# Mamba selective scan gated by a block-quantised feed-forward branch

A Trainium2 kernel in raw Bass, and a series of changes to it. Each change is traced through the code, then its result is given.

The kernel hand-writes one program per engine and orders them only with counting semaphores; here B = 4, NH = 2, TB = 4 and NS = 16. After normalisation, projections, convolution and the quantised feed-forward matmuls, each batch runs NS scan units, each split into NH halves. For a unit, the tensor engine broadcasts a B row into BB_BANK (spread_b) and a C row into one of two CB_BANK banks (spread_c), and the scalar engine copies BB_BANK into the bsb ring (b_copy) and writes the decay exponentials to PSUM. GpSimd forms dbu, the vector engine scans into hb and multiplies by C into the hc ring, and the tensor engine sums hc into Y_BANK with add_up. Remaining feed-forward work of batches 2 and 3 (BACK_STEPS) is interleaved with the units of batch 0 through O_BANK.

## The inputs

The reference program's inputs, by name, type and shape:

~~~text
L0_attn_x: float32 [4, 512, 128]
L0_attn_W_in: float32 [128, 512]
L0_attn_conv_w: float32 [256, 1, 4]
L0_attn_conv_b: float32 [256]
L0_attn_W_x: float32 [256, 32]
L0_attn_W_dt: float32 [256, 256]
L0_attn_b_dt: float32 [256]
L0_attn_A_log: float32 [16]
L0_attn_D: float32 [256]
L0_attn_W_out: float32 [256, 128]
L0_ffn_w_fc: float32 [512, 128]
L0_ffn_b_fc: float32 [512]
L0_ffn_w_proj: float32 [128, 512]
L0_ffn_b_proj: float32 [128]
~~~

## The kernel

This version passes the check below.

~~~python
import concourse.bass as bass
from concourse import mybir
from contextlib import ExitStack
def mamba_gated_ffn_kernel(
    nc: bass.Bass,
    x: bass.AP,
    W_in: bass.AP,
    conv_w: bass.AP,
    conv_b: bass.AP,
    W_x: bass.AP,
    W_dt: bass.AP,
    b_dt: bass.AP,
    A_log: bass.AP,
    D: bass.AP,
    W_out: bass.AP,
    w_fc: bass.AP,
    b_fc: bass.AP,
    w_proj: bass.AP,
    b_proj: bass.AP,
    out: bass.AP,
):
    f32 = mybir.dt.float32
    i32 = mybir.dt.int32
    bf16 = mybir.dt.bfloat16
    ALU = mybir.AluOpType
    ACT = mybir.ActivationFunctionType
    AXX = mybir.AxisListType.X
    P = 128
    B, S, DM = x.shape
    DI = W_dt.shape[0]
    NH = DI // P
    NS = A_log.shape[0]
    TAPS = conv_w.shape[2]
    PAD = TAPS - 1
    HID = w_fc.shape[0]
    KC = HID // P
    TB = S // P
    NB = B * TB
    QB = 32
    M_BITS = 3
    MAGIC = 1.5 * 2.0 ** (23 - M_BITS)
    EXP_MASK = 0x7F800000
    SIGN_OFF = 0x7FFFFFFF
    TINY = 2.0 ** -126
    EPS = 1e-5
    SPLIT = 3
    R = 2 * NS
    x_v = x.rearrange("b (k p) m -> b p k m", p=P)
    out_v = out.rearrange("b (k p) m -> b p k m", p=P)
    ctx = ExitStack()
    with ctx:
        def sb(name, shape, dt=f32):
            return ctx.enter_context(nc.sbuf_tensor(name, shape, dt))
        def sem(name):
            return ctx.enter_context(nc.semaphore(name))
        win = sb("win", [P, 2 * DI])
        wk = sb("wk", [P, TAPS, DI])
        taps = sb("taps", [P, NH, TAPS])
        cb = sb("cb", [P, NH])
        wx3 = sb("wx3", [P, NH, SPLIT, R])
        wdt = sb("wdt", [P, NH, DI])
        bdt = sb("bdt", [P, NH])
        alog = sb("alog", [P, NS])
        aexp = sb("aexp", [P, NS])
        aneg = sb("aneg", [P, NS])
        dskip = sb("dskip", [P, NH])
        diagd = sb("diagd", [P, NH, P])
        wout = sb("wout", [P, NH, DM])
        wfc = sb("wfc", [P, KC, DM])
        wpj = sb("wpj", [P, HID])
        wam = sb("wam", [P, 2 * HID // QB])
        wmg = sb("wmg", [P, 2 * HID // QB])
        wq = sb("wq", [P, 2, HID], bf16)
        wqT = sb("wqT", [P, 2, HID], bf16)
        bias = sb("bias", [SPLIT, HID + DM])
        bhi = sb("bhi", [SPLIT, 2, HID + DM], bf16)
        bres = sb("bres", [SPLIT, 2, HID + DM])
        later = sb("later", [SPLIT, 2])
        bsp = sb("bsp", [SPLIT, HID + DM], bf16)
        ones3 = sb("ones3", [SPLIT, P], bf16)
        ident = sb("ident", [P, P])
        identb = sb("identb", [P, P], bf16)
        sel = sb("sel", [SPLIT * R, R, P], bf16)
        xt = sb("xt", [P, NB, DM])
        xn = sb("xn", [P, NB, DM])
        stat = sb("stat", [P, NB, 6])
        mv = sb("mv", [P, NB, 2])
        std = sb("std", [P, NB])
        rstd = sb("rstd", [P, NB])
        eps = sb("eps", [P, 2])
        xam = sb("xam", [P, NB * DM // QB])
        xmg = sb("xmg", [P, NB * DM // QB])
        xqs = sb("xqs", [P, 2, NB, DM], bf16)
        xq, xqT = xqs[:, 0, :, :], xqs[:, 1, :, :]
        xnT = sb("xnT", [P, B * (PAD + S)])
        xnTb = xnT[:, :].rearrange("p (b s) -> p b s", b=B)
        xc = sb("xc", [P, NH, B, S])
        sz = sb("sz", [P, NH, B, S])
        dts = sb("dts", [P, NH, B, S])
        spv = sb("spv", [P, NH, B, S])
        dtu = spv
        bct = sb("bct", [2 * R, S])
        parts = sb("parts", [SPLIT * R, B, S], bf16)
        hf = sb("hf", [P, 2, TB, HID])
        ham = sb("ham", [P, 2, TB * HID // QB])
        hmg = sb("hmg", [P, 2, TB * HID // QB])
        hq = sb("hq", [P, 2, TB, HID], bf16)
        hqT = sb("hqT", [P, TB, KC, P], bf16)
        g = xn
        cw = hq[:, 0, :, :].rearrange("p a c -> p (a c)").bitcast(f32)
        wtmp = hqT[:, :, :, :].rearrange("p a c t -> p (a c t)").bitcast(f32)
        RB, RH, RC = 4, 2, 4
        bsb = sb("bsb", [P, RB, S])
        dbu = sb("dbu", [P, RB, NH * S])
        hb = xnT[:, 0:RH * NH * S].rearrange("p (r s) -> p r s", r=RH)
        hc = hf[:, :, :, :].rearrange("p a t m -> p (a t m)").rearrange("p (r s) -> p r s", r=RC)
        xin = dbu[:, :, :].rearrange("p r s -> p (r s)")[:, 0:(B - 1) * NH * (PAD + S)].rearrange(
            "p (b h s) -> p b h s", b=B - 1, h=NH)
        yg = sb("yg", [P, NH, S])
        ps = ctx.enter_context(nc.psum_tensor("ps", [P, 8, S], f32))
        ld_x = [sem(f"ld_x{b}") for b in range(B)]
        ld_in = sem("ld_in")
        ld_w = sem("ld_w")
        s_id = sem("s_id")
        s_ident = sem("s_ident")
        s_sel = sem("s_sel")
        s_wk = sem("s_wk")
        s_wm = sem("s_wm")
        s_hm = sem("s_hm")
        s_dtu = sem("s_dtu")
        s_dbu = sem("s_dbu")
        s_v = sem("s_v")
        s_var = sem("s_var")
        s_xn = sem("s_xn")
        s_xmg = sem("s_xmg")
        s_xq = sem("s_xq")
        s_wmg = sem("s_wmg")
        s_wq = sem("s_wq")
        s_bsp = sem("s_bsp")
        s_aneg = sem("s_aneg")
        s_diag = sem("s_diag")
        s_pad = sem("s_pad")
        s_conv = sem("s_conv")
        s_parts = sem("s_parts")
        s_abs = sem("s_abs")
        s_dt = sem("s_dt")
        s_hmg = sem("s_hmg")
        s_hq = sem("s_hq")
        s_scan = sem("s_scan")
        s_hc = sem("s_hc")
        s_yfree = sem("s_yfree")
        s_og = sem("s_og")
        s_res = sem("s_res")
        s_std = sem("s_std")
        s_tev = sem("s_tev")
        s_u = sem("s_u")
        s_mev = sem("s_mev")
        s_vev = sem("s_vev")
        s_hi = sem("s_hi")
        s_gev = sem("s_gev")
        s_g = sem("s_g")
        s_aexp = sem("s_aexp")
        s_spe = sem("s_spe")
        s_ln = sem("s_ln")
        s_bsb = sem("s_bsb")
        s_da = sem("s_da")
        s_tps = sem("s_tps")
        s_mps = sem("s_mps")
        s_vps = sem("s_vps")
        s_bcps = sem("s_bcps")
        s_gps = sem("s_gps")
        s_bps = sem("s_bps")
        s_cps = sem("s_cps")
        s_sum = sem("s_sum")
        s_ops = sem("s_ops")
        s_out = sem("s_out")
        T_BANK, M_BANK, BC_BANK, V_BANK, G_BANK = (0, 1), (2, 3, 4), (5, 1, 5, 4), (6, 7), 0
        DA_BANK, BB_BANK, CB_BANK, Y_BANK, O_BANK = 0, 3, (4, 5), 6, 2
        CREDIT_SCAN, CREDIT_B, CREDIT_SUM = NH * RB, RB, NH * RC
        CREDIT_DA = CREDIT_SCAN - NH + 1
        LEAD, LEAD_COPY = 6, 2
        GATE_AT, PROJ_AT, FINAL_AT = 1, 3, 9
        SKIP_AT = 9
        SILU_AT, STEPS_AT = 15, 13
        BACK_AT = 0
        BACK_LAG = 4
        T_W, T_XQ = B, B + 2
        M_STEPS = ["in0", "in1", "in2", "in3", "fc0", "fc1", "fc2", "fc3"]
        V_STEPS = ["dt0", "dt1", "dt2", "hq0", "dt3", "hq1", "hq2", "hq3"]
        BACK = 2
        BACK_STEPS = [(b, j) for b in range(BACK, B) for j in range(NH + 1)]
        M_SLOTS, V_SLOTS = 2 * NH, NH
        assert M_SLOTS == TB and V_SLOTS == TB * KC // 8
        def in_part(b, i):
            return (i + NH) % M_SLOTS if b == 0 else i
        def m_slot(step, j):
            return M_SLOTS * M_STEPS.index(step) + j
        def v_slot(step, j):
            return V_SLOTS * V_STEPS.index(step) + j
        def conv_done(b, k, j):
            return ((b - 1) * TAPS + k) * NH + j + 1
        def back_step(n):
            k, off = divmod(n - BACK_AT, 2)
            return BACK_STEPS[k] if off == 0 and 0 <= k < len(BACK_STEPS) else None
        def tbank(i):
            return ps[:, T_BANK[i % 2], :]
        def mbank(i):
            return ps[:, M_BANK[i % 3], :]
        def vbank(i):
            return ps[:, V_BANK[i % 2], :]
        def flat(ap):
            return ap.rearrange("p a c -> p (a c)")
        def blocks(ap):
            return ap.rearrange("p (a c) -> p a c", c=QB)
        def spread(ap):
            return ap.unsqueeze(2).broadcast_to([ap.shape[0], ap.shape[1], QB])
        block = ctx.enter_context(nc.Block())
        IN_LOADS = [
            (win[:, :], W_in),
            (cw, conv_w.rearrange("d o k -> o (d k)").broadcast_to([P, DI * TAPS])),
            (cb[:, :], conv_b.rearrange("(h p) -> p h", p=P)),
            (taps[:, :, :], conv_w.rearrange("(h p) o k -> p h (o k)", p=P)),
        ]
        W_LOADS = [
            (wfc[:, :, :], w_fc.rearrange("(c p) k -> p c k", p=P)),
            (wpj[:, :], w_proj),
            (bias[:, 0:HID], b_fc.unsqueeze(0).broadcast_to([SPLIT, HID])),
            (bias[:, HID:HID + DM], b_proj.unsqueeze(0).broadcast_to([SPLIT, DM])),
            (wdt[:, :, :], W_dt.rearrange("(h p) n -> p h n", p=P)),
            (bdt[:, :], b_dt.rearrange("(h p) -> p h", p=P)),
            (alog[:, :], A_log.unsqueeze(0).broadcast_to([P, NS])),
            (dskip[:, :], D.rearrange("(h p) -> p h", p=P)),
            (wout[:, :, :], W_out.rearrange("(h p) n -> p h n", p=P)),
        ] + [(wx3[:, :, k, :], W_x.rearrange("(h p) n -> p h n", p=P)) for k in range(SPLIT)]
        IN_LOADED, LOADED = 16 * len(IN_LOADS), 16 * len(W_LOADS)
        @block.sync
        def _(sp):
            with nc.allow_non_contiguous_dma(reason="per-channel vectors, one element per partition"):
                sp.dma_start(xt[:, 0:TB, :], x_v[0]).then_inc(ld_x[0], 16)
                for dst, src in IN_LOADS:
                    sp.dma_start(dst, src).then_inc(ld_in, 16)
                for b in range(1, B):
                    sp.dma_start(xt[:, b * TB:(b + 1) * TB, :], x_v[b]).then_inc(ld_x[b], 16)
                for dst, src in W_LOADS:
                    sp.dma_start(dst, src).then_inc(ld_w, 16)
            for b in range(B):
                sp.wait_ge(s_res, b + 1)
                sp.dma_start(out_v[b], xt[:, b * TB:(b + 1) * TB, :]).then_inc(s_out, 16)
            sp.wait_ge(s_out, 16 * B)
        @block.gpsimd
        def _(pool):
            pool.memset(ident[:, :], 0.0).then_inc(s_id, 1)
            pool.memset(ones3[:, :], 1.0).then_inc(s_id, 1)
            pool.wait_ge(s_id, 1)
            pool.affine_select(out=ident[:, :], in_=ident[:, :], compare_op=ALU.not_equal, fill=1.0, base=0,
                               pattern=[[-1, P]], channel_multiplier=1).then_inc(s_ident, 1)
            pool.wait_ge(s_ident, 1)
            pool.tensor_copy(identb[:, :], ident[:, :]).then_inc(s_ident, 1)
            pool.wait_ge(ld_in, IN_LOADED)
            pool.tensor_tensor(wk[:, :, :], win[:, 0:DI].unsqueeze(1).broadcast_to([P, TAPS, DI]),
                               cw.rearrange("p (d k) -> p k d", k=TAPS), ALU.mult).then_inc(s_wk, 1)
            pool.wait_ge(s_wmg, 1)
            pool.tensor_tensor(blocks(wtmp[:, 0:HID]), blocks(flat(wfc[:, :, :])), spread(wmg[:, 0:HID // QB]),
                               ALU.add).then_inc(s_wm, 1)
            pool.tensor_tensor(blocks(wtmp[:, HID:2 * HID]), blocks(wpj[:, :]), spread(wmg[:, HID // QB:]),
                               ALU.add).then_inc(s_wm, 1)
            pool.memset(sel[:, :, :], 0.0).then_inc(s_id, 1)
            pool.wait_ge(s_id, 3)
            for k in range(SPLIT):
                pool.affine_select(out=sel[:, :, :], in_=sel[:, :, :], compare_op=ALU.not_equal, fill=1.0,
                                   base=-R * k, pattern=[[-1, R], [0, P]], channel_multiplier=1).then_inc(s_sel, 1)
                pool.wait_ge(s_sel, k + 1)
            for b in range(B):
                pool.wait_ge(s_hmg, b + 1)
                pool.tensor_tensor(blocks(flat(hf[:, b % 2, :, :])), blocks(flat(hf[:, b % 2, :, :])), spread(hmg[:, b % 2, :]),
                                   ALU.add).then_inc(s_hm, 1)
                if b == 0:
                    pool.wait_ge(s_wk, 1)
                if b >= 2:
                    pool.wait_ge(s_vps, v_slot(f"hq{b - 2}", V_SLOTS - 1) + 1)
                pool.wait_ge(s_hm, b + 1)
                pool.tensor_tensor(blocks(flat(hq[:, b % 2, :, :])), blocks(flat(hf[:, b % 2, :, :])),
                                   spread(hmg[:, b % 2, :]), ALU.subtract).then_inc(s_hq, 1)
            def dbu_unit(b, n, unit, ready):
                pool.wait_ge(s_dtu, ready)
                pool.wait_ge(s_bsb, unit)
                pool.tensor_tensor(dbu[:, n % RB, :].rearrange("p (h s) -> p h s", h=NH), dtu[:, :, b, :],
                                   bsb[:, n % RB, :].unsqueeze(1).broadcast_to([P, NH, S]),
                                   ALU.mult).then_inc(s_dbu, 1)
            for n in range(NS):
                dbu_unit(0, n, n + 1, 1)
            with pool.Fori(1, B) as b:
                for n in range(NS):
                    dbu_unit(b, n, pool.snap(pool.to_reg(b * NS + (n + 1))), B)
        @block.scalar
        def _(act):
            act.wait_ge(s_pad, 2)
            act.activation(eps[:, 1:2], eps[:, 0:1], ACT.Sqrt).then_inc(s_std, 1)
            def deviation(b):
                act.wait_ge(s_var, b + 1)
                act.activation(std[:, b * TB:(b + 1) * TB], mv[:, b * TB:(b + 1) * TB, 1], ACT.Sqrt,
                               bias=eps[:, 0:1]).then_inc(s_std, 1)
            def t_out(i, dst, src):
                act.wait_ge(s_tps, i + 1)
                act.activation(dst, src, ACT.Copy).then_inc(s_tev, 1)
            def x_out(b):
                t_out(b, xnTb[:, b, PAD:PAD + S], tbank(b))
            def silus(b):
                for at in range(2 * NH):
                    i, j = m_slot(f"in{b}", at), in_part(b, at)
                    act.wait_ge(s_mps, i + 1)
                    if j < NH and b >= 1:
                        act.activation(xin[:, b - 1, j, PAD:PAD + S], mbank(i), ACT.Copy).then_inc(s_mev, 1)
                    elif j < NH:
                        act.activation(xc[:, j, b, :], mbank(i), ACT.Silu, bias=cb[:, j:j + 1]).then_inc(s_mev, 1)
                    else:
                        act.activation(sz[:, j - NH, b, :], mbank(i), ACT.Silu).then_inc(s_mev, 1)
            def conv_silu(b):
                for j in range(NH):
                    act.wait_ge(s_conv, conv_done(b, TAPS - 1, j))
                    act.activation(xc[:, j, b, :], xc[:, j, b, :], ACT.Silu, bias=cb[:, j:j + 1]).then_inc(s_u, 1)
            def gelus(b):
                if b >= 2:
                    act.wait_ge(s_hq, b - 1)
                for j in range(TB):
                    i = m_slot(f"fc{b}", j)
                    act.wait_ge(s_mps, i + 1)
                    act.activation(hf[:, b % 2, j, :], mbank(i), ACT.Gelu).then_inc(s_mev, 1)
            def hq_out(b, j):
                i = v_slot(f"hq{b}", j)
                src = vbank(i) if b < BACK else ps[:, O_BANK, :]
                act.wait_ge(s_vps, i + 1)
                act.activation(hqT[:, 2 * j:2 * j + 2, :, :],
                               src.bitcast(bf16).rearrange("p (a c t) -> p a c t", a=2, c=KC),
                               ACT.Copy).then_inc(s_vev, 1)
            def g_out(b):
                act.wait_ge(s_gps, b + 1)
                act.activation(g[:, b * TB:(b + 1) * TB, :],
                               ps[:, G_BANK if b < BACK else O_BANK, :].rearrange("p (a c) -> p a c", c=DM),
                               ACT.Copy).then_inc(s_gev, 1)
            def bc_out(b):
                act.wait_ge(s_bcps, b + 1)
                act.activation(parts[:, b, :], ps[0:SPLIT * R, BC_BANK[b], :], ACT.Copy).then_inc(s_hi, 1)
            def dt_out(b):
                for j in range(NH):
                    i = v_slot(f"dt{b}", j)
                    act.wait_ge(s_vps, i + 1)
                    act.activation(spv[:, j, b, :], vbank(i), ACT.Identity, bias=bdt[:, j:j + 1]).then_inc(s_vev, 1)
            def sp_exp(b):
                act.wait_ge(s_abs, b + 1)
                act.activation(dts[:, :, b, :], dts[:, :, b, :], ACT.Exp, scale=-1.0).then_inc(s_spe, 1)
            def sp_ln(b):
                act.wait_ge(s_spe, b + 1)
                act.activation(dts[:, :, b, :], dts[:, :, b, :], ACT.Ln, bias=1.0).then_inc(s_ln, 1)
            def silu_ffn():
                act.wait_ge(s_gev, B)
                act.activation(g[:, :, :], g[:, :, :], ACT.Silu).then_inc(s_g, 1)
            def b_copy(unit, n):
                act.wait_ge(s_bps, unit + 1)
                act.activation(bsb[:, n % RB, :], ps[:, BB_BANK, :], ACT.Copy).then_inc(s_bsb, 1)
            deviation(0)
            x_out(0)
            deviation(1)
            x_out(1)
            deviation(2)
            deviation(3)
            act.wait_ge(ld_in, IN_LOADED)
            silus(0)
            x_out(2)
            silus(1)
            x_out(3)
            silus(2)
            silus(3)
            for k in range(2):
                t_out(T_W + k, wqT[:, k, :], tbank(T_W + k).bitcast(bf16)[:, 0:HID])
            for b in range(B):
                t_out(T_XQ + b, xqT[:, b * TB:(b + 1) * TB, :],
                      tbank(T_XQ + b).bitcast(bf16)[:, 0:S].rearrange("p (a c) -> p a c", c=P))
            conv_silu(1)
            gelus(0)
            gelus(1)
            act.wait_ge(ld_w, LOADED)
            dt_out(0)
            bc_out(0)
            conv_silu(2)
            conv_silu(3)
            dt_out(1)
            gelus(2)
            dt_out(2)
            gelus(3)
            for j in range(V_SLOTS):
                hq_out(0, j)
            bc_out(1)
            dt_out(3)
            act.activation(aexp[:, :], alog[:, :], ACT.Exp).then_inc(s_aexp, 1)
            sp_exp(0)
            g_out(0)
            sp_exp(1)
            sp_exp(2)
            for j in range(V_SLOTS):
                hq_out(1, j)
            sp_exp(3)
            sp_ln(0)
            bc_out(2)
            g_out(1)
            sp_ln(1)
            b_copy(0, 0)
            sp_ln(2)
            bc_out(3)
            b_copy(1, 1)
            sp_ln(3)
            def batch(b, last, reg):
                for n in range(NS):
                    ahead = n + LEAD_COPY
                    if not (reg or last) and back_step(n - BACK_LAG):
                        batch_of, j = back_step(n - BACK_LAG)
                        if j < V_SLOTS:
                            hq_out(batch_of, j)
                        else:
                            g_out(batch_of)
                    if n == SILU_AT and not (reg or last):
                        silu_ffn()
                    if ahead < NS or not last:
                        b_copy(b * NS + ahead, ahead)
                    for j in range(NH):
                        seen = b * (NH * NS) + (NH * n + j + CREDIT_DA)
                        if reg:
                            seen = act.snap(act.to_reg(seen))
                        act.wait_ge(s_aneg, 1)
                        act.wait_ge(s_scan, seen)
                        act.activation(ps[:, DA_BANK + j, 1:S], dts[:, j, b, 1:S], ACT.Exp,
                                       scale=aneg[:, n:n + 1]).then_inc(s_da, 1)
            act.wait_ge(s_dt, 1)
            batch(0, False, False)
            act.wait_ge(s_dt, B)
            with act.Fori(1, B - 1) as b:
                batch(b, False, True)
            batch(B - 1, True, False)
        @block.vector
        def _(v):
            chain = [0]
            def link(ins):
                chain[0] += 1
                ins.then_inc(s_v, 1)
            def linked():
                v.wait_ge(s_v, chain[0])
            v.memset(xnTb[:, :, 0:PAD], 0.0).then_inc(s_pad, 1)
            v.memset(xin[:, :, :, 0:PAD], 0.0)
            v.memset(eps[:, 0:1], EPS).then_inc(s_pad, 1)
            def stats(b):
                v.wait_ge(ld_x[b], 16)
                for k in range(b * TB, (b + 1) * TB):
                    link(v.bn_stats(stat[:, k, :], xt[:, k, :]))
                linked()
                for k in range(b * TB, (b + 1) * TB):
                    last = v.bn_aggr(mv[:, k, :], stat[:, k, :])
                last.then_inc(s_var, 1)
            def normalise(b):
                v.wait_ge(s_std, b + 2)
                link(v.reciprocal(rstd[:, b * TB:(b + 1) * TB], std[:, b * TB:(b + 1) * TB]))
                v.wait_ge(s_var, b + 1)
                linked()
                for k in range(b * TB, (b + 1) * TB):
                    v.tensor_scalar(xn[:, k, :], xt[:, k, :], mv[:, k, 0:1], rstd[:, k:k + 1],
                                    ALU.subtract, ALU.mult).then_inc(s_xn, 1)
            for b in range(B):
                stats(b)
                normalise(b)
            def exponent(am, mg, done):
                link(v.tensor_scalar(am.bitcast(i32), am.bitcast(i32), EXP_MASK, None, ALU.bitwise_and))
                linked()
                v.tensor_scalar(mg, am, TINY, MAGIC, ALU.max, ALU.mult).then_inc(done, 1)
            v.wait_ge(ld_w, LOADED)
            link(v.tensor_reduce(wam[:, 0:HID // QB], blocks(flat(wfc[:, :, :])), AXX, ALU.max,
                                 apply_absolute_value=True))
            link(v.tensor_reduce(wam[:, HID // QB:], blocks(wpj[:, :]), AXX, ALU.max, apply_absolute_value=True))
            linked()
            exponent(wam[:, :], wmg[:, :], s_wmg)
            v.wait_ge(s_xn, NB)
            link(v.tensor_reduce(xam[:, :], blocks(flat(xn[:, :, :])), AXX, ALU.max, apply_absolute_value=True))
            linked()
            exponent(xam[:, :], xmg[:, :], s_xmg)
            v.wait_ge(s_xmg, 1)
            link(v.tensor_tensor(blocks(flat(hf[:, 0, :, :])), blocks(flat(xn[:, :, :])), spread(xmg[:, :]), ALU.add))
            linked()
            v.tensor_tensor(blocks(flat(xq)), blocks(flat(hf[:, 0, :, :])), spread(xmg[:, :]), ALU.subtract).then_inc(s_xq, 1)
            v.wait_ge(s_wm, 2)
            v.wait_ge(s_wmg, 1)
            for k in range(2):
                v.tensor_tensor(blocks(wq[:, k, :]), blocks(wtmp[:, k * HID:(k + 1) * HID]),
                                spread(wmg[:, k * (HID // QB):(k + 1) * (HID // QB)]),
                                ALU.subtract).then_inc(s_wq, 1)
            v.wait_ge(s_ident, 1)
            link(v.tensor_scalar(later[:, 0:1], ident[0:SPLIT, 0:1], 1.0, None, ALU.subtract))
            link(v.tensor_scalar(later[:, 1:2], ident[0:SPLIT, 2:3], -1.0, None, ALU.mult))
            res = bias
            for k in range(SPLIT - 1):
                link(v.tensor_copy(bhi[:, k, :], res[:, :] if k == 0 else res))
                linked()
                link(v.scalar_tensor_tensor(bres[:, k, :], bhi[:, k, :], later[:, k:k + 1],
                                            res[:, :] if k == 0 else res, ALU.mult, ALU.add))
                linked()
                res = bres[:, k, :]
            v.tensor_copy(bsp[:, :], res).then_inc(s_bsp, 1)
            def conv(b):
                for k in range(TAPS):
                    for j in range(NH):
                        src = xin[:, b - 1, j, k:k + S]
                        if k == 0:
                            v.wait_ge(s_mev, m_slot(f"in{b}", j) + 1)
                            ins = v.tensor_scalar(xc[:, j, b, :], src, taps[:, j, 0:1], None, ALU.mult)
                        else:
                            v.wait_ge(s_conv, conv_done(b, k - 1, j))
                            ins = v.scalar_tensor_tensor(xc[:, j, b, :], src, taps[:, j, k:k + 1], xc[:, j, b, :],
                                                         ALU.mult, ALU.add)
                        ins.then_inc(s_conv, 1)
            for k in range(NH):
                diag = v.tensor_scalar(diagd[:, k, :], ident[:, :], dskip[:, k:k + 1], None, ALU.mult)
            diag.then_inc(s_diag, 1)
            def hidden_exponents(b):
                v.wait_ge(s_mev, m_slot(f"fc{b}", TB - 1) + 1)
                link(v.tensor_reduce(ham[:, b % 2, :], blocks(flat(hf[:, b % 2, :, :])), AXX, ALU.max,
                                     apply_absolute_value=True))
                if b >= 2:
                    v.wait_ge(s_hq, b - 1)
                linked()
                exponent(ham[:, b % 2, :], hmg[:, b % 2, :], s_hmg)
            def split(b):
                v.wait_ge(s_hi, b + 1)
                link(v.tensor_tensor(bct[:, :], ps[0:2 * R, BC_BANK[b], :], parts[0:2 * R, b, :], ALU.subtract))
                linked()
                link(v.tensor_copy(parts[0:2 * R, b, :], bct[:, :]))
                linked()
                link(v.tensor_tensor(bct[0:R, :], bct[0:R, :], parts[0:R, b, :], ALU.subtract))
                linked()
                v.tensor_copy(parts[0:R, b, :], bct[0:R, :]).then_inc(s_parts, 1)
            def magnitude(b):
                v.wait_ge(s_vev, v_slot(f"dt{b}", NH - 1) + 1)
                v.tensor_scalar(dts[:, :, b, :].bitcast(i32), spv[:, :, b, :].bitcast(i32), SIGN_OFF, None,
                                ALU.bitwise_and).then_inc(s_abs, 1)
            def time_steps(b):
                v.wait_ge(s_ln, b + 1)
                v.scalar_tensor_tensor(dts[:, :, b, :], spv[:, :, b, :], 0.0, dts[:, :, b, :],
                                       ALU.max, ALU.add).then_inc(s_dt, 1)
                v.wait_ge(s_dt, b + 1)
                v.tensor_tensor(dtu[:, :, b, :], dts[:, :, b, :], xc[:, :, b, :], ALU.mult).then_inc(s_dtu, 1)
            conv(1)
            conv(2)
            hidden_exponents(0)
            conv(3)
            hidden_exponents(1)
            magnitude(0)
            split(0)
            magnitude(1)
            hidden_exponents(2)
            magnitude(2)
            hidden_exponents(3)
            v.wait_ge(s_parts, 1)
            split(1)
            magnitude(3)
            v.wait_ge(s_aexp, 1)
            v.tensor_scalar(aneg[:, :], aexp[:, :], -1.0, None, ALU.mult).then_inc(s_aneg, 1)
            time_steps(0)
            v.wait_ge(s_parts, 2)
            split(2)
            v.wait_ge(s_gev, BACK)
            v.wait_ge(s_parts, 2)
            v.memset(ps[:, DA_BANK:DA_BANK + NH, 0:1], 0.0).then_inc(s_scan, CREDIT_SCAN)
            v.memset(yg[:, 0, 0:1], 0.0).then_inc(s_dbu, CREDIT_B)
            v.memset(yg[:, 0, 1:2], 0.0).then_inc(s_yfree, NH)
            v.memset(yg[:, 0, 2:3], 0.0).then_inc(s_sum, CREDIT_SUM)
            v.wait_ge(s_parts, B - 1)
            split(B - 1)
            v.wait_ge(s_mev, M_SLOTS * len(M_STEPS))
            def scan(b, n, j):
                if j == 0:
                    v.wait_ge(s_dbu, b * NS + n + 1 + CREDIT_B)
                v.wait_ge(s_da, b * (NH * NS) + NH * n + j + 1)
                v.tensor_tensor_scan(hb[:, n % RH, j * S:(j + 1) * S], ps[:, DA_BANK + j, :],
                                     dbu[:, n % RB, j * S:(j + 1) * S],
                                     0.0, ALU.mult, ALU.add).then_inc(s_scan, 1)
            def product(b, n):
                v.wait_ge(s_cps, b * NS + n + 1)
                v.wait_ge(s_scan, b * (NH * NS) + NH * (n + 1) + CREDIT_SCAN)
                v.wait_ge(s_sum, b * (NH * NS) + NH * (n + 1))
                v.tensor_tensor(hc[:, n % RC, :].rearrange("p (h s) -> p h s", h=NH),
                                hb[:, n % RH, :].rearrange("p (h s) -> p h s", h=NH),
                                ps[:, CB_BANK[n % 2], :].unsqueeze(1).broadcast_to([P, NH, S]),
                                ALU.mult).then_inc(s_hc, 1)
            def gate(b):
                v.wait_ge(s_sum, (b + 1) * (NH * NS) + CREDIT_SUM)
                for j in range(NH):
                    v.tensor_tensor(yg[:, j, :], sz[:, j, b, :], ps[:, Y_BANK + j, :], ALU.mult).then_inc(s_yfree, 1)
            def final(b):
                v.wait_ge(s_g, 1)
                v.wait_ge(s_ops, b * TB + TB)
                gb, xb = g[:, bass.ds(b * TB, TB), :], xt[:, bass.ds(b * TB, TB), :]
                v.tensor_tensor(gb, gb, ps[:, O_BANK, :].rearrange("p (a c) -> p a c", c=DM),
                                ALU.mult).then_inc(s_og, 1)
                v.wait_ge(s_og, b + 1)
                v.tensor_tensor(xb, xb, gb, ALU.add).then_inc(s_res, 1)
            def batch(b, first):
                for n in range(NS):
                    if n >= RH or not first:
                        v.wait_ge(s_hc, b * NS + (n - RH) + 1)
                    for j in range(NH):
                        scan(b, n, j)
                    if n >= 1:
                        product(b, n - 1)
                    elif not first:
                        product(b - 1, NS - 1)
                    if first and n == 0:
                        time_steps(1)
                    if first and n == STEPS_AT:
                        for later_batch in range(2, B):
                            time_steps(later_batch)
                    if n == GATE_AT and not first:
                        gate(b - 1)
                    if n == FINAL_AT and not first:
                        final(b - 1)
            batch(0, True)
            with v.Fori(1, B) as b:
                batch(b, False)
            product(B - 1, NS - 1)
            gate(B - 1)
            final(B - 1)
        @block.tensor
        def _(pe):
            def x_turn(b):
                pe.wait_ge(s_xn, TB * (b + 1))
                if b >= 2:
                    pe.wait_ge(s_tev, b - 1)
                for k in range(TB):
                    mm = pe.transpose(tbank(b)[:, k * P:(k + 1) * P], xn[:, b * TB + k, :], ident[:, :])
                mm.then_inc(s_tps, 1)
            def m_free(i):
                if i >= len(M_BANK):
                    pe.wait_ge(s_mev, i - len(M_BANK) + 1)
            def v_free(i):
                if i >= len(V_BANK):
                    pe.wait_ge(s_vev, i - len(V_BANK) + 1)
            def in_proj(b):
                pe.wait_ge(s_tev, b + 1)
                for at in range(2 * NH):
                    i, j = m_slot(f"in{b}", at), in_part(b, at)
                    m_free(i)
                    if j < NH and b == 0:
                        if j == 0:
                            pe.wait_ge(s_wk, 1)
                        for k in range(TAPS):
                            mm = pe.matmul(mbank(i), wk[:, k, j * P:(j + 1) * P], xnTb[:, b, k:k + S],
                                           start=(k == 0), stop=(k == TAPS - 1))
                    else:
                        mm = pe.matmul(mbank(i), win[:, j * P:(j + 1) * P], xnTb[:, b, PAD:PAD + S],
                                       start=True, stop=True)
                    mm.then_inc(s_mps, 1)
            def turn(i, srcs):
                pe.wait_ge(s_tev, i - 1)
                dst = tbank(i).bitcast(bf16)
                for k, src in enumerate(srcs):
                    mm = pe.transpose(dst[:, k * P:(k + 1) * P], src, identb[:, :])
                mm.then_inc(s_tps, 1)
            def fc(b):
                pe.wait_ge(s_tev, T_XQ + b + 1)
                for j in range(TB):
                    i = m_slot(f"fc{b}", j)
                    m_free(i)
                    pe.matmul(mbank(i), ones3[:, :], bsp[:, 0:HID], start=True, stop=False)
                    pe.matmul(mbank(i), xqT[:, b * TB + j, :], wqT[:, 0, :], start=False,
                              stop=True).then_inc(s_mps, 1)
            def hq_turn(b, j):
                pe.wait_ge(s_hq, b + 1)
                i = v_slot(f"hq{b}", j)
                if b < BACK:
                    v_free(i)
                    dst = vbank(i).bitcast(bf16)
                else:
                    pe.wait_ge(s_vev, i)
                    pe.wait_ge(s_gev, b)
                    dst = ps[:, O_BANK, :].bitcast(bf16)
                for a in range(2):
                    for c in range(KC):
                        o = (a * KC + c) * P
                        mm = pe.transpose(dst[:, o:o + P], hq[:, b % 2, 2 * j + a, c * P:(c + 1) * P], identb[:, :])
                mm.then_inc(s_vps, 1)
            def proj(b):
                pe.wait_ge(s_vev, v_slot(f"hq{b}", V_SLOTS - 1) + 1)
                if b >= 1:
                    pe.wait_ge(s_gev, b)
                else:
                    pe.wait_ge(s_tev, T_XQ + B)
                for t in range(TB):
                    dst = ps[:, G_BANK if b < BACK else O_BANK, t * DM:(t + 1) * DM]
                    pe.matmul(dst, ones3[:, :], bsp[:, HID:HID + DM], start=True, stop=False)
                    for c in range(KC):
                        mm = pe.matmul(dst, hqT[:, t, c, :], wqT[:, 1, c * P:(c + 1) * P],
                                       start=False, stop=(c == KC - 1))
                mm.then_inc(s_gps, 1)
            def u_ready(b):
                if b >= 1:
                    pe.wait_ge(s_u, NH * b)
                else:
                    pe.wait_ge(s_mev, m_slot(f"in{b}", 2 * NH - 1) + 1)
            def bc(b):
                u_ready(b)
                if b >= 2:
                    pe.wait_ge(s_parts, b - 1)
                for k in range(NH):
                    mm = pe.matmul(ps[0:SPLIT * R, BC_BANK[b], :], wx3[:, k, :, :].rearrange("p a r -> p (a r)"),
                                   xc[:, k, b, :], start=(k == 0), stop=(k == NH - 1))
                mm.then_inc(s_bcps, 1)
            def dt(b):
                u_ready(b)
                for j in range(NH):
                    i = v_slot(f"dt{b}", j)
                    v_free(i)
                    for k in range(NH):
                        mm = pe.matmul(vbank(i), wdt[:, k, j * P:(j + 1) * P], xc[:, k, b, :],
                                       start=(k == 0), stop=(k == NH - 1))
                    mm.then_inc(s_vps, 1)
            def spread_b(b, n):
                pe.matmul(ps[:, BB_BANK, :], sel[:, n, :], parts[:, b, :], start=True, stop=True).then_inc(s_bps, 1)
            pe.wait_ge(s_ident, 2)
            x_turn(0)
            x_turn(1)
            pe.wait_ge(ld_in, IN_LOADED)
            in_proj(0)
            x_turn(2)
            in_proj(1)
            x_turn(3)
            in_proj(2)
            in_proj(3)
            for k in range(2):
                pe.wait_ge(s_wq, k + 1)
                turn(T_W + k, [wq[:, k, c * P:(c + 1) * P] for c in range(KC)])
            pe.wait_ge(s_xq, 1)
            for b in range(B):
                turn(T_XQ + b, [xq[:, b * TB + k, :] for k in range(TB)])
            pe.wait_ge(s_bsp, 1)
            pe.wait_ge(s_id, 2)
            fc(0)
            fc(1)
            dt(0)
            bc(0)
            dt(1)
            fc(2)
            dt(2)
            fc(3)
            for j in range(V_SLOTS):
                hq_turn(0, j)
            bc(1)
            dt(3)
            proj(0)
            for j in range(V_SLOTS):
                hq_turn(1, j)
            bc(2)
            proj(1)
            pe.wait_ge(s_mev, M_SLOTS * len(M_STEPS))
            pe.wait_ge(s_parts, 1)
            pe.wait_ge(s_sel, SPLIT)
            spread_b(0, 0)
            bc(3)
            pe.wait_ge(s_bsb, 1)
            spread_b(0, 1)
            def spread_c(b, n):
                pe.matmul(ps[:, CB_BANK[n % 2], :], sel[:, NS + n, :], parts[:, b, :],
                          start=True, stop=True).then_inc(s_cps, 1)
            def skip(b, j):
                pe.matmul(ps[:, Y_BANK + j, :], diagd[:, j, :], xc[:, j, b, :], start=False, stop=False,
                          skip_group_check=True)
            def add_up(n, j):
                pe.matmul(ps[:, Y_BANK + j, :], ident[:, :], hc[:, n % RC, j * S:(j + 1) * S],
                          start=(n == 0), stop=(n == NS - 1), skip_group_check=True).then_inc(s_sum, 1)
            def out_proj(b, t):
                pe.wait_ge(s_yfree, (b + 2) * NH)
                for k in range(NH):
                    mm = pe.matmul(ps[:, O_BANK, t * DM:(t + 1) * DM], yg[:, k, t * P:(t + 1) * P],
                                   wout[:, k, :], start=(k == 0), stop=(k == NH - 1))
                mm.then_inc(s_ops, 1)
            def batch(b, last, first=False):
                for n in range(NS):
                    ahead = n + len(CB_BANK)
                    if ahead < NS or not last:
                        pe.wait_ge(s_hc, b * NS + (n + 1))
                        spread_c(b + ahead // NS, ahead % NS)
                    ahead = n + LEAD
                    if ahead < NS or not last:
                        pe.wait_ge(s_bsb, b * NS + ahead)
                        spread_b(b + ahead // NS, ahead % NS)
                    if n == 0:
                        pe.wait_ge(s_yfree, (b + 1) * NH)
                    for j in range(NH):
                        pe.wait_ge(s_hc, b * NS + (n + 1))
                        add_up(n, j)
                    if SKIP_AT <= n < SKIP_AT + NH:
                        skip(b, n - SKIP_AT)
                    if first and back_step(n):
                        batch_of, j = back_step(n)
                        if j < V_SLOTS:
                            hq_turn(batch_of, j)
                        else:
                            proj(batch_of)
                    if PROJ_AT <= n < PROJ_AT + TB and not first:
                        out_proj(b - 1, n - PROJ_AT)
            for n in range(LEAD_COPY, LEAD):
                pe.wait_ge(s_bsb, n)
                spread_b(0, n)
                if n == 2:
                    pe.wait_ge(s_parts, B)
                    for m in range(len(CB_BANK)):
                        spread_c(0, m)
            pe.wait_ge(s_vev, v_slot(f"hq{BACK}", 0))
            pe.wait_ge(s_diag, 1)
            batch(0, False, first=True)
            with pe.Fori(1, B - 1) as b:
                batch(b, False)
            batch(B - 1, True)
            for t in range(TB):
                out_proj(B - 1, t)
_INS = ['L0_attn_x', 'L0_attn_W_in', 'L0_attn_conv_w', 'L0_attn_conv_b', 'L0_attn_W_x', 'L0_attn_W_dt',
        'L0_attn_b_dt', 'L0_attn_A_log', 'L0_attn_D', 'L0_attn_W_out', 'L0_ffn_w_fc', 'L0_ffn_b_fc',
        'L0_ffn_w_proj', 'L0_ffn_b_proj']
_OUTS = [((4, 512, 128), 'float32')]
def kernel(**inputs):
    import numpy as _np
    import concourse.bacc as _bacc
    from concourse import mybir as _mybir
    from concourse.bass_utils import run_bass_kernel_spmd as _run
    nc = _bacc.Bacc("TRN2", target_bir_lowering=False, num_devices=1)
    arrays, args = {}, []
    for name in _INS:
        a = _np.ascontiguousarray(inputs[name])
        arrays[f"in_{name}_dram"] = a
        args.append(nc.dram_tensor(f"in_{name}_dram", a.shape, _mybir.dt.from_np(a.dtype), kind="ExternalInput").ap())
    for i, (shape, dtype) in enumerate(_OUTS):
        dt = _mybir.dt.from_np(_np.dtype(dtype))
        args.append(nc.dram_tensor(f"out_{i}_dram", shape, dt, kind="ExternalOutput").ap())
    mamba_gated_ffn_kernel(nc, *args)
    r = _run(nc, [arrays], core_ids=[0])
    got = tuple(r.results[0][f"out_{i}_dram"] for i in range(len(_OUTS)))
    return got[0]
~~~

## The check

Each version is built for the chip and then run in the instruction-level simulator with its race detector on. The run must end, and the outputs must be finite and agree with the reference within bounds. A version can fail by a data race (a PSUM bank conflict among them), a semaphore race, a deadlock, NaN or inf, wrong values, a read of memory that it has not written, or a refusal by the build. The simulator fills memory that was never written with NaN and refuses most reads of bytes that still belong to an earlier tile.

## Change 1, to the kernel above

~~~diff
--- before.py
+++ after.py
@@ -178,11 +178,11 @@
         DA_BANK, BB_BANK, CB_BANK, Y_BANK, O_BANK = 0, 3, (4, 5), 6, 2
         CREDIT_SCAN, CREDIT_B, CREDIT_SUM = NH * RB, RB, NH * RC
         CREDIT_DA = CREDIT_SCAN - NH + 1
-        LEAD, LEAD_COPY = 6, 2
+        LEAD, LEAD_COPY = 5, 2
         GATE_AT, PROJ_AT, FINAL_AT = 1, 3, 9
         SKIP_AT = 9
         SILU_AT, STEPS_AT = 15, 13
-        BACK_AT = 0
+        BACK_AT = 2
         BACK_LAG = 4
         T_W, T_XQ = B, B + 2
         M_STEPS = ["in0", "in1", "in2", "in3", "fc0", "fc1", "fc2", "fc3"]
@@ -579,14 +579,13 @@
                 v.tensor_tensor_scan(hb[:, n % RH, j * S:(j + 1) * S], ps[:, DA_BANK + j, :],
                                      dbu[:, n % RB, j * S:(j + 1) * S],
                                      0.0, ALU.mult, ALU.add).then_inc(s_scan, 1)
-            def product(b, n):
-                v.wait_ge(s_cps, b * NS + n + 1)
-                v.wait_ge(s_scan, b * (NH * NS) + NH * (n + 1) + CREDIT_SCAN)
-                v.wait_ge(s_sum, b * (NH * NS) + NH * (n + 1))
-                v.tensor_tensor(hc[:, n % RC, :].rearrange("p (h s) -> p h s", h=NH),
-                                hb[:, n % RH, :].rearrange("p (h s) -> p h s", h=NH),
-                                ps[:, CB_BANK[n % 2], :].unsqueeze(1).broadcast_to([P, NH, S]),
-                                ALU.mult).then_inc(s_hc, 1)
+            def product(b, n, j):
+                if j == 0:
+                    v.wait_ge(s_cps, b * NS + n + 1)
+                v.wait_ge(s_scan, b * (NH * NS) + NH * n + j + 1 + CREDIT_SCAN)
+                v.wait_ge(s_sum, b * (NH * NS) + NH * n + j + 1)
+                v.tensor_tensor(hc[:, n % RC, j * S:(j + 1) * S], hb[:, n % RH, j * S:(j + 1) * S],
+                                ps[:, CB_BANK[n % 2], :], ALU.mult).then_inc(s_hc, 1)
             def gate(b):
                 v.wait_ge(s_sum, (b + 1) * (NH * NS) + CREDIT_SUM)
                 for j in range(NH):
@@ -601,14 +600,14 @@
                 v.tensor_tensor(xb, xb, gb, ALU.add).then_inc(s_res, 1)
             def batch(b, first):
                 for n in range(NS):
-                    if n >= RH or not first:
-                        v.wait_ge(s_hc, b * NS + (n - RH) + 1)
                     for j in range(NH):
+                        if n >= RH or not first:
+                            v.wait_ge(s_hc, b * (NH * NS) + NH * (n - RH) + j + 1)
                         scan(b, n, j)
-                    if n >= 1:
-                        product(b, n - 1)
-                    elif not first:
-                        product(b - 1, NS - 1)
+                        if n >= 1:
+                            product(b, n - 1, j)
+                        elif not first:
+                            product(b - 1, NS - 1, j)
                     if first and n == 0:
                         time_steps(1)
                     if first and n == STEPS_AT:
@@ -621,7 +620,8 @@
             batch(0, True)
             with v.Fori(1, B) as b:
                 batch(b, False)
-            product(B - 1, NS - 1)
+            for j in range(NH):
+                product(B - 1, NS - 1, j)
             gate(B - 1)
             final(B - 1)
         @block.tensor
@@ -787,10 +787,14 @@
                     if ahead < NS or not last:
                         pe.wait_ge(s_bsb, b * NS + ahead)
                         spread_b(b + ahead // NS, ahead % NS)
+                    ahead = n + len(CB_BANK)
+                    if ahead < NS or not last:
+                        pe.wait_ge(s_hc, b * (NH * NS) + NH * (n + 1))
+                        spread_c(b + ahead // NS, ahead % NS)
                     if n == 0:
                         pe.wait_ge(s_yfree, (b + 1) * NH)
                     for j in range(NH):
-                        pe.wait_ge(s_hc, b * NS + (n + 1))
+                        pe.wait_ge(s_hc, b * (NH * NS) + NH * n + j + 1)
                         add_up(n, j)
                     if SKIP_AT <= n < SKIP_AT + NH:
                         skip(b, n - SKIP_AT)
@@ -805,7 +809,7 @@
             for n in range(LEAD_COPY, LEAD):
                 pe.wait_ge(s_bsb, n)
                 spread_b(0, n)
-                if n == 2:
+                if n == LEAD_COPY:
                     pe.wait_ge(s_parts, B)
                     for m in range(len(CB_BANK)):
                         spread_c(0, m)
~~~

The change splits product into one multiply per half, recounts s_hc in halves, adds a spread_c block after spread_b, and sets LEAD to 5 and BACK_AT to 2. Two things are to be checked: whether every spread_c in batch writes its CB_BANK bank once per unit and only after both product halves have read it, and whether every BACK_STEPS entry is evacuated before silu_ffn waits on s_gev.

At each n the tensor engine's batch now meets two blocks with `ahead = n + len(CB_BANK)`: the unchanged one before spread_b and the added one behind it. Both call spread_c for the same unit, so the bank is written twice. s_hc rises once per half: product(0, 0, 0) makes it 1 and product(0, 0, 1) makes it 2. The unchanged block still waits `pe.wait_ge(s_hc, b * NS + (n + 1))`, which is 1 at b = 0, n = 0. It then writes unit 2 into CB_BANK[0], bank 4, which product(0, 0, 1) reads. The added block's wait for 2 comes only after that write, so nothing orders the read and the write, and the two engines race on bank 4.

BACK_STEPS has 6 entries. BACK_AT = 2 puts them at tensor steps 2 to 12 and, with BACK_LAG = 4, at scalar steps 6 to 16, of which batch 0 does not have step 16. silu_ffn at n = 15 waits for s_gev of 4 with g_out(3) never issued, so the count stays at 3 and the scalar engine would stop. That second fault lies at step 15; the bank 4 race is met first, at step 0.

Verdict: it fails with a data race.

Result: the version failed with a data race.

~~~text
PsumBankConflict: PSUM bank conflict (core 0): PE WRITE(ps) and the earlier DVE READ(ps) both use PSUM bank 4, partitions 0-31, and nothing orders them: the earlier instruction is DVE instruction #146 and engine PE is only synchronized with DVE instructions through #144. Two engines may not access one 2048-byte PSUM bank within the same 32-partition quadrant at the same time, reads included and whether or not their bytes overlap (here partitions 0-127 on DVE and 0-127 on PE): the bank is one single-ported RAM per partition and the hardware does not arbitrate. On trn2 the NEFF runs to completion and NRT reports TRAINIUM_NC_ERROR_TYPE_PSUM_COLLISION (NRT_EXEC_COMPLETED_WITH_ERR, code 1004), a colliding read can return corrupted data and a colliding Activation or DVE write is mostly dropped; measured for every pairing of a PE write, an Activation read or write and a DVE read or write in one block, clean across quadrants and across banks. Order the two with a semaphore wait, or put them on different banks. (neuron-cc's scheduler fences such pairs, in a pass concourse does not run; Tile serializes the accesses to each PSUM bank.)
[cut]
~~~

## Change 2, to the kernel above

~~~diff
--- before.py
+++ after.py
@@ -178,11 +178,11 @@
         DA_BANK, BB_BANK, CB_BANK, Y_BANK, O_BANK = 0, 3, (4, 5), 6, 2
         CREDIT_SCAN, CREDIT_B, CREDIT_SUM = NH * RB, RB, NH * RC
         CREDIT_DA = CREDIT_SCAN - NH + 1
-        LEAD, LEAD_COPY = 6, 2
+        LEAD, LEAD_COPY = 4, 2
         GATE_AT, PROJ_AT, FINAL_AT = 1, 3, 9
         SKIP_AT = 9
         SILU_AT, STEPS_AT = 15, 13
-        BACK_AT = 0
+        BACK_AT = 1
         BACK_LAG = 4
         T_W, T_XQ = B, B + 2
         M_STEPS = ["in0", "in1", "in2", "in3", "fc0", "fc1", "fc2", "fc3"]
@@ -805,7 +805,7 @@
             for n in range(LEAD_COPY, LEAD):
                 pe.wait_ge(s_bsb, n)
                 spread_b(0, n)
-                if n == 2:
+                if n == LEAD_COPY:
                     pe.wait_ge(s_parts, B)
                     for m in range(len(CB_BANK)):
                         spread_c(0, m)
~~~

The change shortens LEAD from 6 to 4, moves BACK_AT from 0 to 1, and ties the first spread_c calls to LEAD_COPY. Two things are to be checked: whether the last g_out of BACK_STEPS is issued on the scalar engine before silu_ffn waits on s_gev, and whether the s_bps and s_bsb waits still alternate spread_b and b_copy on BB_BANK without a stall.

BACK_STEPS has (4 - 2) * 3 = 6 entries, two steps apart. With BACK_AT = 1 the tensor engine issues them at n = 1, 3, ..., 11 of batch 0, and the scalar engine, through `back_step(n - BACK_LAG)`, evacuates them at n = 5, 7, ..., 15. The last is g_out(3) at n = 15, and its block stands above `if n == SILU_AT`. So g_out(3) is ahead of silu_ffn in the same stream and s_gev reaches 4. Its proj(3), at tensor step 11, needs hq_out(3, 1), which stands at the top of scalar step 13; the scalar steps before it need B rows only up to unit 14, issued at tensor step 10.

Units 0 and 1 are issued explicitly, 2 and 3 by `range(LEAD_COPY, LEAD)`, and batch continues from 4, so every unit occurs once. spread_b of unit u waits for s_bsb of u and raises s_bps to u + 1, the count that b_copy of u waits for.

Scalar step n needs unit n + 2, issued at tensor step n - 2 behind spread_c's wait for product n - 2. That product follows scan n - 1, fed by exponentials of scalar step n - 1. Every wait points to an earlier step, and BB_BANK alternates.

Verdict: it passes the check.

Result: the version passed the check.

## Change 3, on top of change 2

~~~diff
--- before.py
+++ after.py
@@ -178,7 +178,7 @@
         DA_BANK, BB_BANK, CB_BANK, Y_BANK, O_BANK = 0, 3, (4, 5), 6, 2
         CREDIT_SCAN, CREDIT_B, CREDIT_SUM = NH * RB, RB, NH * RC
         CREDIT_DA = CREDIT_SCAN - NH + 1
-        LEAD, LEAD_COPY = 4, 2
+        LEAD, LEAD_COPY = 5, 2
         GATE_AT, PROJ_AT, FINAL_AT = 1, 3, 9
         SKIP_AT = 9
         SILU_AT, STEPS_AT = 15, 13
@@ -579,14 +579,13 @@
                 v.tensor_tensor_scan(hb[:, n % RH, j * S:(j + 1) * S], ps[:, DA_BANK + j, :],
                                      dbu[:, n % RB, j * S:(j + 1) * S],
                                      0.0, ALU.mult, ALU.add).then_inc(s_scan, 1)
-            def product(b, n):
-                v.wait_ge(s_cps, b * NS + n + 1)
-                v.wait_ge(s_scan, b * (NH * NS) + NH * (n + 1) + CREDIT_SCAN)
-                v.wait_ge(s_sum, b * (NH * NS) + NH * (n + 1))
-                v.tensor_tensor(hc[:, n % RC, :].rearrange("p (h s) -> p h s", h=NH),
-                                hb[:, n % RH, :].rearrange("p (h s) -> p h s", h=NH),
-                                ps[:, CB_BANK[n % 2], :].unsqueeze(1).broadcast_to([P, NH, S]),
-                                ALU.mult).then_inc(s_hc, 1)
+            def product(b, n, j):
+                if j == 0:
+                    v.wait_ge(s_cps, b * NS + n + 1)
+                v.wait_ge(s_scan, b * (NH * NS) + NH * n + j + 1 + CREDIT_SCAN)
+                v.wait_ge(s_sum, b * (NH * NS) + NH * n + j + 1)
+                v.tensor_tensor(hc[:, n % RC, j * S:(j + 1) * S], hb[:, n % RH, j * S:(j + 1) * S],
+                                ps[:, CB_BANK[n % 2], :], ALU.mult).then_inc(s_hc, 1)
             def gate(b):
                 v.wait_ge(s_sum, (b + 1) * (NH * NS) + CREDIT_SUM)
                 for j in range(NH):
@@ -601,14 +600,14 @@
                 v.tensor_tensor(xb, xb, gb, ALU.add).then_inc(s_res, 1)
             def batch(b, first):
                 for n in range(NS):
-                    if n >= RH or not first:
-                        v.wait_ge(s_hc, b * NS + (n - RH) + 1)
                     for j in range(NH):
+                        if n >= RH or not first:
+                            v.wait_ge(s_hc, b * (NH * NS) + NH * (n - RH) + j + 1)
                         scan(b, n, j)
-                    if n >= 1:
-                        product(b, n - 1)
-                    elif not first:
-                        product(b - 1, NS - 1)
+                        if n >= 1:
+                            product(b, n - 1, j)
+                        elif not first:
+                            product(b - 1, NS - 1, j)
                     if first and n == 0:
                         time_steps(1)
                     if first and n == STEPS_AT:
@@ -621,7 +620,8 @@
             batch(0, True)
             with v.Fori(1, B) as b:
                 batch(b, False)
-            product(B - 1, NS - 1)
+            for j in range(NH):
+                product(B - 1, NS - 1, j)
             gate(B - 1)
             final(B - 1)
         @block.tensor
@@ -779,14 +779,14 @@
                 mm.then_inc(s_ops, 1)
             def batch(b, last, first=False):
                 for n in range(NS):
-                    ahead = n + len(CB_BANK)
-                    if ahead < NS or not last:
-                        pe.wait_ge(s_hc, b * NS + (n + 1))
-                        spread_c(b + ahead // NS, ahead % NS)
                     ahead = n + LEAD
                     if ahead < NS or not last:
                         pe.wait_ge(s_bsb, b * NS + ahead)
                         spread_b(b + ahead // NS, ahead % NS)
+                    ahead = n + len(CB_BANK)
+                    if ahead < NS or not last:
+                        pe.wait_ge(s_hc, b * (NH * NS) + NH * (n + 1))
+                        spread_c(b + ahead // NS, ahead % NS)
                     if n == 0:
                         pe.wait_ge(s_yfree, (b + 1) * NH)
                     for j in range(NH):
~~~

The change splits product into one multiply per half with s_hc counted in halves, raises LEAD to 5, and places spread_b before spread_c in the tensor engine's batch. Two things are to be checked: whether spread_b's wait on s_bsb can be met without the spread_c now behind it, and whether every add_up runs only after s_hc shows its own half of hc written.

At tensor step n, spread_b issues unit n + 5 and waits for the copy of unit n + 4, made at scalar step n + 2. That step follows the exponentials of unit n + 1, which wait for scan(b, n, 1). On the vector engine that scan stands behind product(b, n - 1, 0), whose spread_c was issued at tensor step n - 3. The spread_c now behind spread_b writes unit n + 2, which none of these needs, so the wait can be met.

s_hc now gains 2 per unit, so half j of unit n is written at b * 32 + 2 * n + j + 1. add_up still waits `pe.wait_ge(s_hc, b * NS + (n + 1))`. In most steps spread_c's wait for b * 32 + 2 * (n + 1) comes first and covers both halves.

In the last batch `if ahead < NS or not last` drops spread_c at n = 14. The last count seen is 96 + 28 = 124 from step 13. add_up(14, 0) waits for 48 + 15 = 63, already passed, but product(3, 14, 0) is count 125. It reads hc slot 2 with no order against that write: a data race.

Verdict: it fails with a data race.

Result: the version failed with a data race.

~~~text
RaceCondition: Single-core race (core 0)
READ(hf) without proper synchronization with prior op WRITE(hf) which is DVE instruction #408, but this READ is only synchronized with DVE instructions through #406.
Prior Instruction I-1915 : DVE TensorTensor wait:S[s_sum]>=R[DVE_tmp_1831] out=[dt.float32@hf_set+2048:[[4096, 128], [1, 512]]] in=[dt.float32@xnT_set:[[2060, 128], [1, 512]], dt.float32@ps_set+2048:[[4096, 128], [1, 512]]] op=AluOpType.mult  update:S[s_hc]++1
Current Instruction I-2828 :  PE Matmult wait:S[s_hc]>=63 out=[dt.float32@ps_set+3072:[[4096, 128], [1, 512]]] in=[dt.float32@hf_set+2048:[[4096, 128], [1, 512]], dt.float32@ident_set:[[128, 128], [1, 128]]] start_tensor_calc=False stop_tensor_calc=False tile_size=(128, 128) tile_position=(0, 0)  update:S[s_sum]++1
~~~

## Change 4, to the kernel above

~~~diff
--- before.py
+++ after.py
@@ -178,7 +178,7 @@
         DA_BANK, BB_BANK, CB_BANK, Y_BANK, O_BANK = 0, 3, (4, 5), 6, 2
         CREDIT_SCAN, CREDIT_B, CREDIT_SUM = NH * RB, RB, NH * RC
         CREDIT_DA = CREDIT_SCAN - NH + 1
-        LEAD, LEAD_COPY = 6, 2
+        LEAD, LEAD_COPY = 5, 2
         GATE_AT, PROJ_AT, FINAL_AT = 1, 3, 9
         SKIP_AT = 9
         SILU_AT, STEPS_AT = 15, 13
@@ -579,14 +579,13 @@
                 v.tensor_tensor_scan(hb[:, n % RH, j * S:(j + 1) * S], ps[:, DA_BANK + j, :],
                                      dbu[:, n % RB, j * S:(j + 1) * S],
                                      0.0, ALU.mult, ALU.add).then_inc(s_scan, 1)
-            def product(b, n):
-                v.wait_ge(s_cps, b * NS + n + 1)
-                v.wait_ge(s_scan, b * (NH * NS) + NH * (n + 1) + CREDIT_SCAN)
-                v.wait_ge(s_sum, b * (NH * NS) + NH * (n + 1))
-                v.tensor_tensor(hc[:, n % RC, :].rearrange("p (h s) -> p h s", h=NH),
-                                hb[:, n % RH, :].rearrange("p (h s) -> p h s", h=NH),
-                                ps[:, CB_BANK[n % 2], :].unsqueeze(1).broadcast_to([P, NH, S]),
-                                ALU.mult).then_inc(s_hc, 1)
+            def product(b, n, j):
+                if j == 0:
+                    v.wait_ge(s_cps, b * NS + n + 1)
+                v.wait_ge(s_scan, b * (NH * NS) + NH * n + j + 1 + CREDIT_SCAN)
+                v.wait_ge(s_sum, b * (NH * NS) + NH * n + j + 1)
+                v.tensor_tensor(hc[:, n % RC, j * S:(j + 1) * S], hb[:, n % RH, j * S:(j + 1) * S],
+                                ps[:, CB_BANK[n % 2], :], ALU.mult).then_inc(s_hc, 1)
             def gate(b):
                 v.wait_ge(s_sum, (b + 1) * (NH * NS) + CREDIT_SUM)
                 for j in range(NH):
@@ -601,14 +600,14 @@
                 v.tensor_tensor(xb, xb, gb, ALU.add).then_inc(s_res, 1)
             def batch(b, first):
                 for n in range(NS):
-                    if n >= RH or not first:
-                        v.wait_ge(s_hc, b * NS + (n - RH) + 1)
                     for j in range(NH):
+                        if n >= RH or not first:
+                            v.wait_ge(s_hc, b * (NH * NS) + NH * (n - RH) + j + 1)
                         scan(b, n, j)
-                    if n >= 1:
-                        product(b, n - 1)
-                    elif not first:
-                        product(b - 1, NS - 1)
+                        if n >= 1:
+                            product(b, n - 1, j)
+                        elif not first:
+                            product(b - 1, NS - 1, j)
                     if first and n == 0:
                         time_steps(1)
                     if first and n == STEPS_AT:
@@ -621,7 +620,8 @@
             batch(0, True)
             with v.Fori(1, B) as b:
                 batch(b, False)
-            product(B - 1, NS - 1)
+            for j in range(NH):
+                product(B - 1, NS - 1, j)
             gate(B - 1)
             final(B - 1)
         @block.tensor
@@ -779,18 +779,18 @@
                 mm.then_inc(s_ops, 1)
             def batch(b, last, first=False):
                 for n in range(NS):
-                    ahead = n + len(CB_BANK)
-                    if ahead < NS or not last:
-                        pe.wait_ge(s_hc, b * NS + (n + 1))
-                        spread_c(b + ahead // NS, ahead % NS)
                     ahead = n + LEAD
                     if ahead < NS or not last:
                         pe.wait_ge(s_bsb, b * NS + ahead)
                         spread_b(b + ahead // NS, ahead % NS)
+                    ahead = n + len(CB_BANK)
+                    if ahead < NS or not last:
+                        pe.wait_ge(s_hc, b * (NH * NS) + NH * (n + 1))
+                        spread_c(b + ahead // NS, ahead % NS)
                     if n == 0:
                         pe.wait_ge(s_yfree, (b + 1) * NH)
                     for j in range(NH):
-                        pe.wait_ge(s_hc, b * NS + (n + 1))
+                        pe.wait_ge(s_hc, b * (NH * NS) + NH * n + j + 1)
                         add_up(n, j)
                     if SKIP_AT <= n < SKIP_AT + NH:
                         skip(b, n - SKIP_AT)
@@ -805,7 +805,7 @@
             for n in range(LEAD_COPY, LEAD):
                 pe.wait_ge(s_bsb, n)
                 spread_b(0, n)
-                if n == 2:
+                if n == LEAD_COPY:
                     pe.wait_ge(s_parts, B)
                     for m in range(len(CB_BANK)):
                         spread_c(0, m)
~~~

The change splits product into one multiply per half, recounts the s_hc waits in halves, lowers LEAD to 5, and issues spread_b before spread_c. Two things are to be checked: whether every s_hc threshold in scan's loop, spread_c and add_up names the half of hb, CB_BANK or hc it guards, and whether spread_b's s_bsb wait can be met without the spread_c behind it.

s_hc starts at 0 and product(b, n, j) raises it to b * 32 + 2 * n + j + 1. Before scan(b, n, j) the wait is that count for unit n - RH and the same j: the product that last read this half of hb slot n % 2. For n below 2 in later batches the formula names units 14 and 15 of the batch before. spread_c of unit n + 2 overwrites CB_BANK[n % 2] and waits for b * 32 + 2 * (n + 1), both halves of unit n. add_up(n, j) waits for exactly product(b, n, j). product's s_sum wait, with 8 credits, means add_up of unit n - 4, half j, has released the hc half.

spread_b at step n issues unit n + 5 and waits for the copy of unit n + 4, at scalar step n + 2. That copy follows the exponentials of unit n + 1, which need scan(b, n, 1). In the vector stream this scan stands behind product(b, n - 1, 0), whose C row was issued at tensor step n - 3. The spread_c behind spread_b carries unit n + 2 and is not needed yet. In batch 0 an hq_out or g_out ahead of that copy in scalar step n + 2 needs tensor step n - 2, which is earlier, so the wait is met.

Verdict: it passes the check.

Result: the version passed the check.

## Change 5, on top of change 4

~~~diff
--- before.py
+++ after.py
@@ -182,7 +182,7 @@
         GATE_AT, PROJ_AT, FINAL_AT = 1, 3, 9
         SKIP_AT = 9
         SILU_AT, STEPS_AT = 15, 13
-        BACK_AT = 0
+        BACK_AT = 2
         BACK_LAG = 4
         T_W, T_XQ = B, B + 2
         M_STEPS = ["in0", "in1", "in2", "in3", "fc0", "fc1", "fc2", "fc3"]
@@ -783,14 +783,10 @@
                     if ahead < NS or not last:
                         pe.wait_ge(s_bsb, b * NS + ahead)
                         spread_b(b + ahead // NS, ahead % NS)
-                    ahead = n + len(CB_BANK)
-                    if ahead < NS or not last:
-                        pe.wait_ge(s_hc, b * (NH * NS) + NH * (n + 1))
-                        spread_c(b + ahead // NS, ahead % NS)
                     if n == 0:
                         pe.wait_ge(s_yfree, (b + 1) * NH)
                     for j in range(NH):
-                        pe.wait_ge(s_hc, b * (NH * NS) + NH * n + j + 1)
+                        pe.wait_ge(s_hc, b * NS + (n + 1))
                         add_up(n, j)
                     if SKIP_AT <= n < SKIP_AT + NH:
                         skip(b, n - SKIP_AT)
~~~

The change removes spread_c and its s_hc wait from the tensor engine's batch, gives add_up the threshold b * NS + (n + 1), and sets BACK_AT to 2. Two things are to be checked: whether every product finds its s_cps count reached with its own unit in CB_BANK, and whether add_up's wait on s_hc covers the half of hc that it reads.

spread_c was called in two places: before the batches, for `m in range(len(CB_BANK))`, and inside batch. The diff removes the second, so only the C rows of units 0 and 1 of batch 0 are ever broadcast and s_cps ends at 2. product(0, 2, 0) waits for 3, so the vector engine would stop there, at its step 3.

s_hc counts halves: product(0, 0, 0) makes it 1 and product(0, 0, 1) makes it 2. In the vector stream scan(0, 1, 1) stands between them. Both add_up calls of unit 0 wait `pe.wait_ge(s_hc, b * NS + (n + 1))`, which is 1. The first reads the half that count 1 announces. add_up(0, 1) reads the second half of hc slot 0 on the same count, with no wait on product(0, 0, 1) and no spread_c wait in front of it.

That unordered read of hf's storage is a data race at tensor step 0, whose earlier waits need nothing beyond unit 1's exponentials and the copy of unit 4 behind them. It precedes the starved unit 2. It also precedes a third fault: BACK_AT = 2 places g_out(3) at scalar step 16, which batch 0 does not have, so silu_ffn's wait at step 15 could not be met.

Verdict: it fails with a data race.

Result: the version failed with a data race.

~~~text
RaceCondition: Single-core race (core 0)
READ(hf) without proper synchronization with prior op WRITE(hf) which is DVE instruction #146, but this READ is only synchronized with DVE instructions through #144.
Prior Instruction I-1314 : DVE TensorTensor wait:S[s_sum]>=2 out=[dt.float32@hf_set+512:[[4096, 128], [1, 512]]] in=[dt.float32@xnT_set+512:[[2060, 128], [1, 512]], dt.float32@ps_set+2048:[[4096, 128], [1, 512]]] op=AluOpType.mult  update:S[s_hc]++1
Current Instruction I-2239 :  PE Matmult wait:S[s_hc]>=1 out=[dt.float32@ps_set+3584:[[4096, 128], [1, 512]]] in=[dt.float32@hf_set+512:[[4096, 128], [1, 512]], dt.float32@ident_set:[[128, 128], [1, 128]]] start_tensor_calc=True stop_tensor_calc=False tile_size=(128, 128) tile_position=(0, 0)  update:S[s_sum]++1
~~~
